# A change to a kernel

A Trainium2 kernel in Tile for eight cores. Each change is traced through the code before it is run; then its result is given, and at the end why.

## The inputs

From the reference program:

~~~python
kernel_name = 'mk_cond_seq_d2_seqx_r2_1871d7'
~~~

The reference program's inputs, by name, type and shape, before any split over the cores:

~~~text
x: bfloat16 [8, 512, 576]
cond_1152: bfloat16 [8, 576]
L0_cond_W_qkv: bfloat16 [576, 1728]
L0_cond_b_qkv: bfloat16 [1728]
L0_cond_W_proj: bfloat16 [576, 576]
L0_cond_b_proj: bfloat16 [576]
L0_cond_W_fc1: bfloat16 [576, 2304]
L0_cond_b_fc1: bfloat16 [2304]
L0_cond_W_fc2: bfloat16 [2304, 576]
L0_cond_b_fc2: bfloat16 [576]
L0_cond_W_ada: bfloat16 [576, 3456]
L0_cond_b_ada: bfloat16 [3456]
L1_cond_P: bfloat16 [576, 64]
L1_cond_W: bfloat16 [2016, 576]
L1_cond_b: bfloat16 [2016]
~~~

## The kernel

This version passes the check below. Lines that stand in the diff are not repeated here, as marked.

~~~python
import numpy as np
import concourse.bass as bass
from concourse import mybir
from concourse.libnrt import (
    PhysicalAddress,
    get_dma_mask_from_physical,
    logical_to_physical_core_id,
)
BF = mybir.dt.bfloat16
F32 = mybir.dt.float32
U32 = mybir.dt.uint32
ALU = mybir.AluOpType
ACT = mybir.ActivationFunctionType
L, C, H, D, FF, R = 512, 576, 16, 36, 2304, 64
NV = 2016
EPS = 1e-6
def input_shard_spec():
    return {
        "x": (("core_a", "core_b", "hbm"), None, None),
        "cond_1152": (("core_a", "core_b", "hbm"), None),
    }
def _kw(j):
    return 128 if j < 4 else 64
def _kb(j):
    return 128 if j < 4 else 65
def kernel(tc, ins, outs):
    nc = tc.nc
    V, S, G, T = nc.vector, nc.scalar, nc.gpsimd, nc.tensor
    x, c = ins["x"], ins["cond_1152"]
# ... lines 30 to 41 stand in the diff
            "WadaB": "i", "W1": "i", "gath2": "i", "qkd": "j", "gath0": "j", "WadaA": "k", "gath1": "k"}
    with (
        tc.sbuf_pool(name="w", bufs=1) as wp,
        tc.sbuf_pool(name="s2", bufs=2) as s2,
        tc.sbuf_pool(name="qr", bufs=2) as qp,
        tc.psum_pool(name="pa", bufs=2) as pa,
        tc.psum_pool(name="pb", bufs=1) as pb,
        tc.tile_pool(name="dr", bufs=1, space=bass.MemoryType.DRAM) as dp,
    ):
        def wt(shape, dt, name):
# ... lines 52 to 58 stand in the diff
        Wqkv = wt([128, 5, 3 * C], BF, "Wqkv")
        Wpr = wt([128, 5, C], BF, "Wpr")
        b2b = wt([128, C], BF, "b2b")
        P = wt([128, 5, R], BF, "P")
        WL = wt([126, 16, C], BF, "WL")
        bL = wt([126, 16], BF, "bL")
        def load_w(t, w, b, c0, c1, o, eng):
            n = c1 - c0
            eng.dma_start(out=t[:, 0:4, o:o + n], in_=w[0:512, c0:c1].rearrange("(k p) c -> p k c", p=128))
            eng.dma_start(out=t[0:64, 4, o:o + n], in_=w[512:576, c0:c1])
            eng.dma_start(out=t[64:65, 4, o:o + n], in_=b[c0:c1].rearrange("(o c) -> o c", o=1))
        wada, bada = ins["L0_cond_W_ada"], ins["L0_cond_b_ada"]
        wqkv, bqkv = ins["L0_cond_W_qkv"], ins["L0_cond_b_qkv"]
        Pd = ins["L1_cond_P"]
        SPO = {mybir.EngineType.SP}
        with tc.manual_schedule(engines=SPO):
            for i in range(2):
# ... lines 76 to 82 stand in the diff
            load_w(Wqkv, wqkv, bqkv, 0, C, 0, nc.sync)
            load_w(Wqkv, wqkv, bqkv, C, 2 * C, C, nc.sync)
            load_w(Wqkv, wqkv, bqkv, 2 * C, 3 * C, 2 * C, nc.sync)
        def bg_loads():
            wl = ins["L1_cond_W"].rearrange("(p t) c -> p t c", t=16)
            for s_ in range(4):
                load_w(WadaB, wada, bada, (2 + s_) * C, (3 + s_) * C, s_ * C, nc.sync)
                yield
            load_w(Wpr, ins["L0_cond_W_proj"], ins["L0_cond_b_proj"], 0, C, 0, nc.sync)
            nc.sync.dma_start(out=off_s[:], in_=offs_d[:, :])
            yield
            nc.sync.dma_start(out=bL[:], in_=ins["L1_cond_b"].rearrange("(p t) -> p t", t=16))
            for s_ in range(4):
                nc.sync.dma_start(out=WL[:, 4 * s_:4 * s_ + 4, :], in_=wl[:, 4 * s_:4 * s_ + 4, :])
                yield
            nc.sync.dma_start(out=b2b[:], in_=ins["L0_cond_b_fc2"].rearrange("(o c) -> o c", o=1).broadcast_to([128, C]))
            yield
        idf = con[:, 0:128]
# ... lines 101 to 117 stand in the diff
        pcol = pb.tile([128, 5], F32, name="pcol", tag="qr")
        V.memset(pcol[:, 4:5], 0.0)
        for j in range(5):
            T.matmul(pcol[0:_kw(j), j:j + 1], lhsT=crow[0:1, j * 128:j * 128 + _kw(j)], rhs=ones_b[0:1, 0:1], start=True, stop=True)
        S.activation(sce[:], pcol[:], ACT.Exp, scale=-1.0)
        V.tensor_scalar(sce[:], sce[:], 1.0, None, ALU.add)
        V.reciprocal(sce[:], sce[:])
        V.tensor_tensor(scF[:], pcol[:], sce[:], ALU.mult)
        V.tensor_copy(scT[:], scF[:])
        V.memset(scT[64:65, 4:5], 1.0)
        scB = wt([128, 5, 128], BF, "scB")
        G.tensor_copy(scB[:], scT[:, :, None].broadcast_to([128, 5, 128]))
# ... lines 130 to 136 stand in the diff
                    T.matmul(pt[0:w, j:j + 1], lhsT=W_[0:_kb(k), k, o_ + j * 128:o_ + j * 128 + w],
                             rhs=scT[0:_kb(k), k:k + 1], start=(k == 0), stop=(k == 4))
            if s in (1, 4):
                V.tensor_scalar(ada[:, s, 0:4], pt[:, 0:4], 1.0, None, ALU.add)
                V.tensor_scalar(ada[0:64, s, 4:5], pt[0:64, 4:5], 1.0, None, ALU.add)
            else:
                V.tensor_copy(ada[:, s, 0:4], pt[:, 0:4])
                V.tensor_copy(ada[0:64, s, 4:5], pt[0:64, 4:5])
        def halves(ap):
            return ap.rearrange("p (n c) -> p n c", n=2)
# ... lines 147 to 158 stand in the diff
        CP = 640
        hT = wt([128, 5, L], BF, "hT")
        oT = wt([128, 4, 5, 128], BF, "oT")
        h2T = wt([128, 5, L], BF, "h2T")
        for t in (hT, h2T):
            G.memset(t[64:65, 4, :], 1.0)
        st = wt([128, 8, 2, 6], F32, "st")
        mv = wt([128, 8, 2], F32, "mv")
        rs = wt([128, 8], F32, "rs")
        def ln_rows(dst, src, t0, nt, sl):
            for t in range(t0, t0 + nt):
                for g in range(2):
# ... lines 171 to 178 stand in the diff
            for j in range(5):
# ... lines 180 to 186 stand in the diff
                else:
                    V.tensor_scalar(dst[0:w, j, t0 * 128:(t0 + nt) * 128], pt[0:w, 0:nt * 128],
                                    ada[0:w, s_sc, j:j + 1], ada[0:w, s_sh, j:j + 1], ALU.mult, ALU.add)
# ... lines 190 to 269 stand in the diff
                V.tensor_scalar(sg[:], sg[:], -1.0, None, ALU.add)
                break
# ... lines 272 to 297 stand in the diff
            with tc.manual_schedule(engines=SPO):
                for sec in range(2):
                    for h in range(H):
                        r0 = sec * C + 36 * h
                        a, b = max(r0, m * 128), min(r0 + 36, (m + 1) * 128)
                        if a < b:
                            p = 64 * (h % 2) + a - r0
                            eng = nc.sync if nd % 2 else nc.gpsimd
# ... lines 306 to 351 stand in the diff
        gm = ada_row(5, "gm")
        V.tensor_tensor(b2b[:], b2b[:], gm[:], ALU.mult)
        W2 = wt([128, 18, C], BF, "W2")
        W1 = wt([128, 5, FF], BF, "W1")
        with tc.manual_schedule(engines=SPO):
            nc.sync.dma_start(out=W2[:], in_=ins["L0_cond_W_fc2"].rearrange("(k p) c -> p k c", p=128))
# ... lines 358 to 370 stand in the diff
            V.tensor_tensor_reduce(out=vj[:], in0=WL[:, t, :], in1=scs[:], scale=1.0, scalar=0.0, op0=ALU.mult, op1=ALU.add,
                                   accum_out=v[:, t:t + 1])
        V.tensor_tensor(v[:], v[:], bL[:], ALU.add)
        vd = dp.tile([64 + NV + 64, 1], F32, name="vd")
        zz = wt([1, 64], F32, "zz")
        G.memset(zz[:], 0.0)
# ... lines 377 to 423 stand in the diff
        def proj(t0, nt):
# ... lines 425 to 438 stand in the diff
            mod_T(h2T, xh2, t0, nt, 4, 3)
        proj(0, 2)
        proj(2, 2)
        gT = wt([128, 18, L], BF, "gT")
        def fc1(t0, nt):
            a, b = t0 * 128, (t0 + nt) * 128
            for m in range(0, 18, 2):
                p1 = pa.tile([128, 2, HQ], F32, name="pf1", tag="mm")
                for i in range(2):
                    for k in range(5):
                        T.matmul(p1[:, i, :], lhsT=W1[0:_kb(k), k, (m + i) * 128:(m + i + 1) * 128], rhs=h2T[0:_kb(k), k, a:b],
                                 start=(k == 0), stop=(k == 4))
                S.activation(gT[:, m:m + 2, a:b], p1[:], ACT.Gelu_apprx_tanh)
        fc1(0, 2)
        fc1(2, 2)
        x3 = wt([128, 4, CP], BF, "x3")
        G.memset(x3[:, :, C:CP], 0.0)
        ob = wt([128, 4, C], BF, "ob")
        x3T = wt([128, 4, 5, 128], BF, "x3T")
        zT = wt([64, 4, 128], BF, "zT")
        for t in range(4):
            ts = slice(t * 128, (t + 1) * 128)
            pf = pa.tile([128, 2, 512], F32, name="pf2", tag="ss")
            for n in range(2):
                for k in range(18):
                    T.matmul(pf[:, n, 0:288], lhsT=gT[:, k, ts], rhs=W2[:, k, n * 288:(n + 1) * 288], start=(k == 0), stop=(k == 17))
            V.tensor_tensor(halves(x3[:, t, 0:C]), pf[:, :, 0:288], halves(gm[:]), ALU.mult)
# ... lines 466 to 472 stand in the diff
                T.matmul(pz[:], lhsT=U[0:_kw(j), j, :], rhs=x3T[0:_kw(j), t, j, :], start=(j == 0), stop=(j == 4))
            V.tensor_copy(zT[:, t, :], pz[:])
            for n in range(2):
                cs = slice(n * 288, (n + 1) * 288)
                pr = pa.tile([128, 512], F32, name="pr", tag="mm")
                T.matmul(pr[:, 0:288], lhsT=zT[:, t, :], rhs=Gf[:, cs], start=True, stop=True)
                V.tensor_tensor(ob[:, t, cs], pr[:, 0:288], x3[:, t, cs], ALU.add)
        gath0 = wt([128, 7, C], BF, "gath0")
        gath1 = wt([128, 7, C], BF, "gath1")
        gath2 = wt([128, 2, 7, C], BF, "gath2")
        gath = [gath0[:], gath1[:], gath2[:, 0], gath2[:, 1]]
        with tc.collective(replica_groups=[list(range(8))], shared_outs=[gath0[:], gath1[:], gath2[:]], sems=4) as cc:
            for t in range(4):
                for arm in tc.SwitchCoreId([mybir.EngineType.Pool, mybir.EngineType.SP]):
                    rank = arm.logical % 8
                    root = logical_to_physical_core_id(arm.logical - rank, arm.node_id_4, trn_type="TRN2")
                    if rank == 0:
                        if t == 0:
                            cc.wait_entry_barrier(synchronizes=[gath0[:], gath1[:], gath2[:]])
                        total = 0
                        for r in range(1, 8):
                            src = logical_to_physical_core_id(arm.logical + r, arm.node_id_4, trn_type="TRN2")
                            total += bin(get_dma_mask_from_physical(src, root)).count("1")
                        nc.sync.dma_start(out=out[0, t * 128:(t + 1) * 128, :], in_=ob[:, t, :])
                        cc.wait_inc(cc.sems[t], total, acquire=[gath[t]])
                        nc.sync.dma_start(out=out[1:8, t * 128:(t + 1) * 128, :].rearrange("b p c -> p b c"), in_=gath[t])
                    else:
                        pa_ = PhysicalAddress.from_phys(root, node_id=arm.node_id_4)
                        cc.remote_dma(gath[t][:, rank - 1, :], ob[:, t, :], remote_sem=cc.sems[t],
                                      pid=pa_.pnc, routing_id=pa_.rid, dma_engine_mask=get_dma_mask_from_physical(arm.pa.phys, root))
~~~

## The check

Each version is built for the chip and then run in the instruction-level simulator with its race detector on. The run must end, and the outputs must be finite and agree with the reference within bounds. A version can fail by a data race, a semaphore race, a deadlock, NaN or inf, wrong values, a read of memory that it has not written, or a refusal by the build. The simulator fills memory that was never written with NaN and refuses most reads of bytes that still belong to an earlier tile. Tile gives a tile its slot at its first write; tiles of one tag take their slots in the order in which the code first writes them, while other ready work may be reordered; a deadlock over slots is found when the kernel is built.

## Change 1, to the kernel above

~~~diff
--- before.py
+++ after.py
@@ -30,12 +30,11 @@
     out = outs[0]
     eye = np.eye(128, dtype=np.float32)
     iu = np.triu(np.ones((64, 64), np.float32), 1)
-    consts = np.zeros((128, 128 + 64 * 3), np.float32)
+    consts = np.zeros((128, 256), np.float32)
     consts[:, :128] = eye
     consts[:64, 128:192] = iu
     consts[:64, 192:256] = iu + 0.5 * np.eye(64)
-    consts[:64, 256:320] = 1.5 * np.eye(64)
-    consts_d = nc.inline_tensor(consts, "consts_f")
+    consts_d = nc.inline_tensor(consts.astype(mybir.dt.np(BF)), "consts_f")
     offs = np.array([[64 + i * 63 - i * (i - 1) // 2 - i - 1] for i in range(64)], np.uint32)
     offs_d = nc.inline_tensor(offs, "offs_c")
     TAGS = {"hT": "a", "x3T": "a", "WL": "g", "gT": "g", "Wqkv": "h", "W2": "h",
@@ -52,7 +51,8 @@
             return wp.tile(shape, dt, name=name, tag=TAGS.get(name, name))
         xt = wt([128, 4, C], BF, "xt")
         crow = wt([1, C], BF, "crow")
-        con = wt([128, 320], F32, "con")
+        conb = wt([128, 256], BF, "conb")
+        con = wt([128, 256], F32, "con")
         off_s = wt([64, 1], U32, "off_s")
         WadaA = wt([128, 5, 2 * C], BF, "WadaA")
         WadaB = wt([128, 5, 4 * C], BF, "WadaB")
@@ -76,7 +76,7 @@
                 nc.sync.dma_start(out=xt[:, 2 * i:2 * i + 2, :], in_=x[0, 256 * i:256 * i + 256, :].rearrange("(t p) c -> p t c", p=128))
                 if i == 0:
                     nc.sync.dma_start(out=crow[:], in_=c[:, :])
-            nc.sync.dma_start(out=con[:], in_=consts_d[:, :])
+            nc.sync.dma_start(out=conb[:], in_=consts_d[:, :])
             nc.sync.dma_start(out=P[:, 0:4, :], in_=Pd[0:512, :].rearrange("(k p) c -> p k c", p=128))
             nc.sync.dma_start(out=P[0:64, 4, :], in_=Pd[512:576, :])
             load_w(WadaA, wada, bada, 0, 2 * C, 0, nc.sync)
@@ -101,17 +101,18 @@
         id64 = con[0:64, 0:64]
         mSU = con[0:64, 128:192]
         mN = con[0:64, 192:256]
-        I15 = con[0:64, 256:320]
+        V.tensor_copy(con[:], conb[:])
+        idb = conb[:, 0:128]
         ones_b = wt([128, 128], BF, "ones_b")
         G.memset(ones_b[:], 1.0)
         ones_f = wt([128, 128], F32, "ones_f")
         G.memset(ones_f[:], 1.0)
         epst = wt([128, 1], F32, "epst")
         G.memset(epst[:], EPS)
+        mhalf = wt([128, 4], F32, "mhalf")
+        G.memset(mhalf[:], -0.5)
         warm = wt([128, 1], F32, "warm")
-        S.activation(warm[:], epst[:], ACT.Ln)
-        idb = wt([128, 128], BF, "idb")
-        G.tensor_copy(idb[:], idf)
+        S.activation(warm[:], epst[:], ACT.Exp)
         scT = wt([128, 5], BF, "scT")
         scF = wt([128, 5], F32, "scF")
         sce = wt([128, 5], F32, "sce")
@@ -130,7 +131,7 @@
         ada = wt([128, 6, 5], F32, "ada")
         def ada_col(s):
             W_, o_ = (WadaA, s * C) if s < 2 else (WadaB, (s - 2) * C)
-            pt = pb.tile([128, 5], F32, name="pada", tag="qr")
+            pt = pa.tile([128, 5], F32, name="pada", tag="mm")
             for j in range(5):
                 w = _kw(j)
                 for k in range(5):
@@ -147,12 +148,12 @@
         def ada_row(s, name):
             g = wt([128, C], BF, name)
             o_ = (s - 2) * C
-            pt = pa.tile([128, 2, 512], F32, name="pgr", tag="ss")
             for n in range(2):
+                pt = pa.tile([128, 512], F32, name="pgr", tag="mm")
                 for k in range(5):
-                    T.matmul(pt[:, n, 0:288], lhsT=scB[0:_kb(k), k, :],
+                    T.matmul(pt[:, 0:288], lhsT=scB[0:_kb(k), k, :],
                              rhs=WadaB[0:_kb(k), k, o_ + n * 288:o_ + (n + 1) * 288], start=(k == 0), stop=(k == 4))
-            S.activation(halves(g[:]), pt[:, :, 0:288], ACT.Copy)
+                V.tensor_copy(g[:, n * 288:(n + 1) * 288], pt[:, 0:288])
             return g
         ada_col(0)
         ada_col(1)
@@ -171,8 +172,8 @@
                     V.bn_stats(st[:, sl + t, g, :], src[:, t, g * 288:(g + 1) * 288])
                 V.bn_aggr(mv[:, sl + t, :], st[:, sl + t, :, :])
             a, b = sl + t0, sl + t0 + nt
-            S.activation(rs[:, a:b], mv[:, a:b, 1], ACT.Ln, bias=epst[:])
-            S.activation(rs[:, a:b], rs[:, a:b], ACT.Exp, scale=-0.5)
+            V.tensor_scalar(rs[:, a:b], mv[:, a:b, 1], EPS, None, ALU.add)
+            G.tensor_tensor(rs[:, a:b], rs[:, a:b], mhalf[:, 0:nt], ALU.pow)
             for t in range(t0, t0 + nt):
                 V.tensor_scalar(dst[:, t, :], src[:, t, :], mv[:, sl + t, 0:1], rs[:, sl + t:sl + t + 1], ALU.subtract, ALU.mult)
         def mod_T(dst, src, t0, nt, s_sc, s_sh):
@@ -180,7 +181,7 @@
                 w = _kw(j)
                 pt = pa.tile([128, L], BF, name="ptr", tag="mm")
                 for t in range(nt):
-                    T.transpose(pt[0:w, t * 128:(t + 1) * 128], src[:, t0 + t, j * 128:j * 128 + w], idb[:])
+                    T.transpose(pt[0:w, t * 128:(t + 1) * 128], src[:, t0 + t, j * 128:j * 128 + w], idb)
                 if j % 2:
                     S.activation(dst[0:w, j, t0 * 128:(t0 + nt) * 128], pt[0:w, 0:nt * 128], ACT.Identity,
                                  scale=ada[0:w, s_sc, j:j + 1], bias=ada[0:w, s_sh, j:j + 1])
@@ -190,80 +191,83 @@
         xh = wt([128, 4, C], BF, "xh")
         ln_rows(xh, xt, 0, 4, 0)
         mod_T(hT, xh, 0, 4, 1, 0)
-        def sq(name, dt=F32):
-            return qp.tile([64, 64], dt, name=name)
-        def mm64(lhsT, rhs, name):
-            pt = pb.tile([64, 64], F32, name=name, tag="qr")
-            T.matmul(pt[:], lhsT=lhsT, rhs=rhs, start=True, stop=True)
-            return pt
-        def tr64(src, name):
-            pt = pb.tile([64, 64], F32, name=name, tag="qr")
-            T.transpose(pt[:], src, id64)
-            return pt
+        pads = {}
+        def pad(name, n=1, bufs=2):
+            if name not in pads:
+                pads[name] = [0, []]
+                for b in range(bufs):
+                    t = wp.tile([128, n, 128], F32, name="%s_%d" % (name, b))
+                    G.memset(t[:], 0.0)
+                    pads[name][1].append(t)
+            e = pads[name]
+            e[0] += 1
+            return e[1][e[0] % len(e[1])]
+        for nm, n, bufs in (("Gram", 1, 1), ("Wb", 2, 2), ("t1", 1, 1), ("ct", 1, 1), ("Us", 1, 1), ("LT", 1, 1)):
+            pad(nm, n, bufs)
+        PT = wt([128, 640], F32, "PT")
+        G.memset(PT[:], 0.0)
+        def q(t, i=0):
+            return t[0:64, i, 0:64]
+        def mmq(out, lt, li, rt, ri):
+            T.matmul(out, lhsT=lt[:, li, :], rhs=rt[:, ri, 0:64], start=True, stop=True)
+        def psq(name, n=1):
+            return pb.tile([128, n, 64], F32, name=name, tag="qr")
         Pf = wt([128, 5, R], F32, "Pf")
         G.tensor_copy(Pf[:, 0:4, :], P[:, 0:4, :])
         G.tensor_copy(Pf[0:64, 4, :], P[0:64, 4, :])
-        PT = wt([64, C], F32, "PT")
+        pG = pb.tile([64, 64], F32, name="pG", tag="qr")
+        for j in range(5):
+            T.matmul(pG[:], lhsT=Pf[0:_kw(j), j, :], rhs=Pf[0:_kw(j), j, :], start=(j == 0), stop=(j == 4))
+        Gm = pad("Gram")
+        V.tensor_copy(q(Gm), pG[:])
         for j0, j1 in ((0, 4), (4, 5)):
             pt = pb.tile([64, 512], F32, name="ppt", tag="qr")
             n = sum(_kw(j) for j in range(j0, j1))
             for j in range(j0, j1):
                 w = _kw(j)
                 T.transpose(pt[:, (j - j0) * 128:(j - j0) * 128 + w], Pf[0:w, j, :], idf[0:w, 0:w])
-            V.tensor_copy(PT[:, j0 * 128:j0 * 128 + n], pt[:, 0:n])
-        pG = pb.tile([64, 64], F32, name="pG", tag="qr")
-        for j in range(5):
-            T.matmul(pG[:], lhsT=Pf[0:_kw(j), j, :], rhs=Pf[0:_kw(j), j, :], start=(j == 0), stop=(j == 4))
-        Gm = wt([64, 64], F32, "Gram")
-        V.tensor_copy(Gm[:], pG[:])
+            S.activation(PT[0:64, j0 * 128:j0 * 128 + n], pt[:, 0:n], ACT.Copy)
         jk = wt([64, 64], F32, "jk")
         dg = wt([64, 1], F32, "dg")
-        V.tensor_tensor(jk[:], Gm[:], id64, ALU.mult)
-        V.tensor_reduce(dg[:], jk[:], mybir.AxisListType.X, ALU.add)
-        S.activation(dg[:], dg[:], ACT.Ln)
-        S.activation(dg[:], dg[:], ACT.Exp, scale=-0.5)
-        Wb = qp.tile([64, 2, 64], F32, name="Wb")
-        V.tensor_scalar(Wb[:, 0, :], id64, dg[:], None, ALU.mult)
-        V.tensor_scalar(Wb[:, 1, :], id64, dg[:], None, ALU.mult)
-        Wm, Wt_ = Wb[:, 0, :], Wb[:, 1, :]
+        V.tensor_tensor_reduce(out=jk[:], in0=q(Gm), in1=id64, scale=1.0, scalar=0.0, op0=ALU.mult, op1=ALU.add, accum_out=dg[:])
+        G.tensor_tensor(dg[:], dg[:], mhalf[0:64, 0:1], ALU.pow)
+        Wb = pad("Wb")
+        V.tensor_scalar(q(Wb, 0), id64, dg[:], None, ALU.mult)
+        V.tensor_scalar(q(Wb, 1), id64, dg[:], None, ALU.mult)
         for it in range(7):
-            p1 = mm64(Gm[:], Wt_, "p1")
-            t1 = sq("t1")
-            V.tensor_copy(t1[:], p1[:])
-            p2 = mm64(Wt_, t1[:], "p2")
-            ct = sq("ct")
-            V.tensor_tensor(ct[:], p2[:], mN, ALU.mult)
-            pw = pb.tile([64, 2, 64], F32, name="pw", tag="qr")
-            T.matmul(pw[:, 0, :], lhsT=ct[:], rhs=Wm, start=True, stop=True)
-            T.matmul(pw[:, 1, :], lhsT=Wm, rhs=ct[:], start=True, stop=True)
-            Wn = qp.tile([64, 2, 64], F32, name="Wb")
-            V.scalar_tensor_tensor(Wn[:], Wb[:], 1.5, pw[:], ALU.mult, ALU.subtract)
+            p1 = psq("p1")
+            mmq(p1[:, 0], Gm, 0, Wb, 1)
+            t1 = pad("t1")
+            V.tensor_copy(q(t1), p1[0:64, 0])
+            p2 = psq("p2")
+            mmq(p2[:, 0], Wb, 1, t1, 0)
+            ct = pad("ct")
+            V.tensor_tensor(q(ct), p2[0:64, 0], mN, ALU.mult)
+            pw = psq("pw", 2)
+            mmq(pw[:, 0], ct, 0, Wb, 0)
+            mmq(pw[:, 1], Wb, 0, ct, 0)
+            Wn = pad("Wb")
+            V.scalar_tensor_tensor(Wn[0:64, :, 0:64], Wb[0:64, :, 0:64], 1.5, pw[0:64], ALU.mult, ALU.subtract)
             Wb = Wn
-            Wm, Wt_ = Wb[:, 0, :], Wb[:, 1, :]
         U = wt([128, 5, R], BF, "U")
         Q1 = wt([64, 2, 64], F32, "Q1")
         UT = wt([64, C], BF, "UT")
-        pu = pb.tile([128, 512], F32, name="pu", tag="qr")
-        T.matmul(pu[0:64, 448:512], lhsT=Wt_, rhs=PT[:, 0:64], start=True, stop=True)
+        pu = pb.tile([128, 6, 64], F32, name="pu", tag="qr")
+        T.matmul(pu[:, 5], lhsT=Wb[:, 1, :], rhs=PT[:, 0:64], start=True, stop=True)
         for j in range(5):
-            w = _kw(j)
-            T.matmul(pu[0:w, j * 64:(j + 1) * 64], lhsT=PT[:, j * 128:j * 128 + w], rhs=Wt_, start=True, stop=True)
-        V.tensor_copy(Q1[:, 0, :], pu[0:64, 0:64])
-        V.tensor_copy(Q1[:, 1, :], pu[0:64, 448:512])
-        V.tensor_copy(U[:, 0:4, :], pu[:, 0:256].rearrange("p (k r) -> p k r", k=4))
-        V.tensor_copy(U[0:64, 4, :], pu[0:64, 256:320])
-        for n in range(2):
-            put = pb.tile([64, 512], F32, name="put", tag="qr")
-            T.matmul(put[:, 0:288], lhsT=Wt_, rhs=PT[:, n * 288:(n + 1) * 288], start=True, stop=True)
-            V.tensor_copy(UT[:, n * 288:(n + 1) * 288], put[:, 0:288])
+            T.matmul(pu[:, j], lhsT=PT[:, j * 128:(j + 1) * 128], rhs=Wb[:, 1, 0:64], start=True, stop=True)
+        V.tensor_copy(Q1[:], pu[0:64, 0:6:5, :])
+        V.tensor_copy(U[:], pu[:, 0:5, :])
+        put = pb.tile([64, 640], BF, name="put", tag="qr")
+        for j in range(5):
+            T.transpose(put[:, j * 128:(j + 1) * 128], U[:, j, :], idb)
+        V.tensor_copy(UT[:], put[:, 0:C])
         VV = Q1
         sg = None
         NSW = 12
         for it in range(NSW + 1):
-            jj = sq("jj")
             d = qp.tile([64, 1], F32, name="d")
-            V.tensor_tensor(jj[:], VV[:, 0, :], id64, ALU.mult)
-            V.tensor_reduce(d[:], jj[:], mybir.AxisListType.X, ALU.add)
+            V.tensor_tensor_reduce(out=jk[:], in0=VV[:, 0, :], in1=id64, scale=1.0, scalar=0.0, op0=ALU.mult, op1=ALU.add, accum_out=d[:])
             sg = qp.tile([64, 1], F32, name="sg")
             V.tensor_scalar(sg[:], d[:], 0.0, 2.0, ALU.is_ge, ALU.mult)
             if it == NSW:
@@ -272,26 +276,27 @@
             u = qp.tile([64, 1], F32, name="u")
             V.scalar_tensor_tensor(u[:], sg[:], -1.0, d[:], ALU.add, ALU.add)
             V.reciprocal(u[:], u[:])
-            Us = sq("Us")
-            V.scalar_tensor_tensor(Us[:], VV[:, 0, :], u[:], mSU, ALU.mult, ALU.mult)
-            LT = sq("LT")
-            G.tensor_tensor(LT[:], VV[:, 1, :], mSU, ALU.mult)
-            pv2 = pb.tile([64, 2, 64], F32, name="pv2", tag="qr")
-            T.matmul(pv2[:, 0, :], lhsT=LT[:], rhs=Us[:], start=True, stop=True)
-            T.matmul(pv2[:, 1, :], lhsT=Us[:], rhs=LT[:], start=True, stop=True)
+            Us, LT = pad("Us"), pad("LT")
+            V.scalar_tensor_tensor(q(Us), VV[:, 0, :], u[:], mSU, ALU.mult, ALU.mult)
+            G.tensor_tensor(q(LT), VV[:, 1, :], mSU, ALU.mult)
+            pv2 = psq("pv2", 2)
+            mmq(pv2[:, 0], LT, 0, Us, 0)
+            mmq(pv2[:, 1], Us, 0, LT, 0)
             VV = qp.tile([64, 2, 64], F32, name="VV")
-            V.tensor_tensor(VV[:], Q1[:], pv2[:], ALU.subtract)
+            V.tensor_tensor(VV[:], Q1[:], pv2[0:64], ALU.subtract)
         qkd = wt([128, 9, L], BF, "qkd")
+        nd = 0
         qkp = [wt([128, 8, L], BF, "qp"), wt([128, 8, L], BF, "kp")]
         done = set()
         sent = set()
         nd = 0
         bg = bg_loads()
-        for i, m in enumerate((0, 1, 4, 5, 6, 2, 7, 3, 8)):
+        def qk_chunk(m, on_act):
+            nonlocal nd
             pq = pa.tile([128, L], F32, name="pq", tag="mm")
             for k in range(5):
                 T.matmul(pq[:], lhsT=Wqkv[0:_kb(k), k, m * 128:(m + 1) * 128], rhs=hT[0:_kb(k), k, :], start=(k == 0), stop=(k == 4))
-            if i % 2 and i < 4:
+            if on_act:
                 S.activation(qkd[:, m, :], pq[:], ACT.Copy)
             else:
                 V.tensor_copy(qkd[:, m, :], pq[:])
@@ -306,46 +311,62 @@
                             nd += 1
                             eng.dma_start(out=qkp[sec][p:p + b - a, h // 2, :], in_=qkd[a - m * 128:b - m * 128, m, :])
                 next(bg, None)
-        with tc.manual_schedule(engines=SPO):
-            for _ in bg:
-                pass
         va = wt([128, 4, H, 37], BF, "va")
         G.memset(va[:, :, :, 36:37], 1.0)
-        for t in range(4):
-            pv = pa.tile([128, 2, 512], F32, name="pv", tag="ss")
+        def v_tile(t):
             for n in range(2):
+                pv = pa.tile([128, 512], F32, name="pv", tag="mm")
                 for k in range(5):
-                    T.matmul(pv[:, n, 0:288], lhsT=hT[0:_kb(k), k, t * 128:(t + 1) * 128],
+                    T.matmul(pv[:, 0:288], lhsT=hT[0:_kb(k), k, t * 128:(t + 1) * 128],
                              rhs=Wqkv[0:_kb(k), k, 2 * C + n * 288:2 * C + (n + 1) * 288], start=(k == 0), stop=(k == 4))
-            V.tensor_copy(va[:, t, :, 0:36].rearrange("p (n h) d -> p n h d", n=2),
-                          pv[:, :, 0:288].rearrange("p n (h d) -> p n h d", d=36))
+                V.tensor_copy(va[:, t, 8 * n:8 * n + 8, 0:36], pv[:, 0:288].rearrange("p (h d) -> p h d", d=36))
         o = wt([128, 4, CP], BF, "o")
         G.memset(o[:, :, C:CP], 1.0)
         qT, kT = qkp
         HQ = 256
-        def attention(hf):
+        pTs = {}
+        def scores(hf, hp):
             q0 = hf * HQ
-            for hp in range(8):
-                pT = s2.tile([128, 2, 2, 2, HQ], BF, name="pT")
-                for kk in range(2):
-                    ps = pa.tile([128, 2, 2, HQ], F32, name="ps", tag="ss")
-                    for i in range(2):
-                        kt = 2 * kk + i
-                        for e in range(2):
-                            T.matmul(ps[:, e, i, :], lhsT=kT[64 * e:64 * e + 36, hp, kt * 128:(kt + 1) * 128],
-                                     rhs=qT[64 * e:64 * e + 36, hp, q0:q0 + HQ], start=True, stop=True)
-                    S.activation(pT[:, kk], ps[:], ACT.Exp, scale=1.0 / 6.0)
-                po = pb.tile([128, 2, 2, 37], F32, name="po")
-                for qt in range(2):
+            pT = s2.tile([128, 2, 2, 2, HQ], BF, name="pT", bufs=3)
+            pTs[hf, hp] = pT
+            for kk in range(2):
+                ps = pa.tile([128, 2, 2, HQ], F32, name="ps", tag="ss")
+                for i in range(2):
+                    kt = 2 * kk + i
                     for e in range(2):
-                        for kt in range(4):
-                            T.matmul(po[:, qt, e, :], lhsT=pT[:, kt // 2, e, kt % 2, qt * 128:(qt + 1) * 128],
-                                     rhs=va[:, kt, 2 * hp + e, :], start=(kt == 0), stop=(kt == 3))
-                rc = s2.tile([128, 2, 2, 1], F32, name="rc")
-                V.reciprocal(rc[:], po[:, :, :, 36:37])
-                V.tensor_tensor(o[:, 2 * hf:2 * hf + 2, hp * 72:(hp + 1) * 72].rearrange("p t (e d) -> p t e d", e=2),
-                                po[:, :, :, 0:36], rc[:].broadcast_to([128, 2, 2, 36]), ALU.mult)
-        attention(0)
+                        T.matmul(ps[:, e, i, :], lhsT=kT[64 * e:64 * e + 36, hp, kt * 128:(kt + 1) * 128],
+                                 rhs=qT[64 * e:64 * e + 36, hp, q0:q0 + HQ], start=True, stop=True)
+                S.activation(pT[:, kk], ps[:], ACT.Exp, scale=1.0 / 6.0)
+        def values(hf, hp):
+            pT = pTs.pop((hf, hp))
+            po = pb.tile([128, 2, 2, 37], F32, name="po")
+            for qt in range(2):
+                for e in range(2):
+                    for kt in range(4):
+                        T.matmul(po[:, qt, e, :], lhsT=pT[:, kt // 2, e, kt % 2, qt * 128:(qt + 1) * 128],
+                                 rhs=va[:, kt, 2 * hp + e, :], start=(kt == 0), stop=(kt == 3))
+            rc = s2.tile([128, 2, 2, 1], F32, name="rc")
+            V.reciprocal(rc[:], po[:, :, :, 36:37])
+            V.tensor_tensor(o[:, 2 * hf:2 * hf + 2, hp * 72:(hp + 1) * 72].rearrange("p t (e d) -> p t e d", e=2),
+                            po[:, :, :, 0:36], rc[:].broadcast_to([128, 2, 2, 36]), ALU.mult)
+        qk_chunk(0, True)
+        qk_chunk(4, False)
+        qk_chunk(5, True)
+        scores(0, 0)
+        qk_chunk(1, False)
+        scores(0, 1)
+        for t in range(4):
+            v_tile(t)
+        values(0, 0)
+        for hp, m in ((2, 6), (3, 2), (4, 7), (5, 3), (6, 8), (7, None)):
+            if m is not None:
+                qk_chunk(m, False)
+            scores(0, hp)
+            values(0, hp - 1)
+        with tc.manual_schedule(engines=SPO):
+            for _ in bg:
+                pass
+        values(0, 7)
         ada_col(3)
         ada_col(4)
         ga = ada_row(2, "ga")
@@ -358,13 +379,14 @@
             load_w(W1, ins["L0_cond_W_fc1"], ins["L0_cond_b_fc1"], 0, FF, 0, nc.sync)
         scd = wt([128, C], F32, "scd")
         scs = wt([126, C], F32, "scs")
-        psc = pa.tile([128, 2, 512], F32, name="psc", tag="ss")
-        for j in range(5):
-            w = _kw(j)
-            V.tensor_scalar(scd[0:w, j * 128:j * 128 + w], idf[0:w, 0:w], scF[0:w, j:j + 1], None, ALU.mult)
-            T.matmul(psc[0:126, j // 4, (j % 4) * 128:(j % 4) * 128 + w], lhsT=ones_f[0:w, 0:126], rhs=scd[0:w, j * 128:j * 128 + w], start=True, stop=True)
-        S.activation(scs[:, 0:512], psc[0:126, 0, :], ACT.Copy)
-        S.activation(scs[:, 512:576], psc[0:126, 1, 0:64], ACT.Copy)
+        for j0, j1 in ((0, 4), (4, 5)):
+            psc = pa.tile([128, 512], F32, name="psc", tag="mm")
+            for j in range(j0, j1):
+                w = _kw(j)
+                V.tensor_scalar(scd[0:w, j * 128:j * 128 + w], idf[0:w, 0:w], scF[0:w, j:j + 1], None, ALU.mult)
+                T.matmul(psc[:, (j - j0) * 128:(j - j0) * 128 + w], lhsT=ones_f[0:w, :], rhs=scd[0:w, j * 128:j * 128 + w], start=True, stop=True)
+            n = sum(_kw(j) for j in range(j0, j1))
+            V.tensor_copy(scs[:, j0 * 128:j0 * 128 + n], psc[0:126, 0:n])
         v = wt([126, 16], F32, "v")
         vj = wt([126, C], F32, "vj")
         for t in range(16):
@@ -377,47 +399,56 @@
         nc.sync.dma_start(out=vd[0:64, :].rearrange("n o -> o n"), in_=zz[:])
         nc.sync.dma_start(out=vd[64 + NV:, :].rearrange("n o -> o n"), in_=zz[:])
         nc.sync.dma_start(out=vd[64:64 + NV, :].rearrange("(p t) o -> p (t o)", t=16), in_=v[:])
-        Au = wt([64, 64], F32, "Au")
-        G.indirect_dma_start(out=Au[:], out_offset=None, in_=vd[:, :],
+        Au = pad("Au", 1, 1)
+        B, N, Zs = pad("B", 1, 1), pad("N", 1, 1), pad("Zs", 1, 1)
+        EF = pad("EF", 2)
+        Ar = wt([64, 64], F32, "Ar")
+        G.indirect_dma_start(out=Ar[:], out_offset=None, in_=vd[:, :],
                              in_offset=bass.IndirectOffsetOnAxis(ap=off_s[:, 0:1], axis=0))
         SC = 2.0 ** -10
-        V.scalar_tensor_tensor(Au[:], Au[:], SC, mSU, ALU.mult, ALU.mult)
-        pAT = tr64(Au[:], "pAT")
-        B = wt([64, 64], F32, "B")
-        V.tensor_tensor(B[:], Au[:], pAT[:], ALU.subtract)
-        N = wt([64, 64], F32, "N")
-        V.tensor_copy(N[:], mm64(B[:], B[:], "pN")[:])
-        pN2 = mm64(N[:], N[:], "pN2")
+        V.scalar_tensor_tensor(q(Au), Ar[:], SC, mSU, ALU.mult, ALU.mult)
+        pAT = pb.tile([128, 128], F32, name="pAT", tag="qr")
+        T.transpose(pAT[:], Au[:, 0, :], idf)
+        V.tensor_tensor(q(B), q(Au), pAT[0:64, 0:64], ALU.subtract)
+        pN = psq("pN")
+        mmq(pN[:, 0], B, 0, B, 0)
+        V.tensor_copy(q(N), pN[0:64, 0])
+        pN2 = psq("pN2")
+        mmq(pN2[:, 0], N, 0, N, 0)
         N2 = wt([64, 64], F32, "N2")
-        V.tensor_copy(N2[:], pN2[:])
+        V.tensor_copy(N2[:], pN2[0:64, 0])
         ev = wt([64, 64], F32, "ev")
-        Zs = wt([64, 64], F32, "Zs")
         V.tensor_scalar(ev[:], N2[:], 1.0 / 24, None, ALU.mult)
-        V.scalar_tensor_tensor(ev[:], N[:], -0.5, ev[:], ALU.mult, ALU.add)
-        V.tensor_scalar(Zs[:], N2[:], 1.0 / 120, None, ALU.mult)
-        V.scalar_tensor_tensor(Zs[:], N[:], -1.0 / 6, Zs[:], ALU.mult, ALU.add)
-        V.tensor_tensor(Zs[:], Zs[:], id64, ALU.add)
-        pod = mm64(B[:], Zs[:], "pod")
-        EF = qp.tile([64, 2, 64], F32, name="EF")
-        V.tensor_tensor(EF[:, 0, :], ev[:], pod[:], ALU.subtract)
-        V.tensor_tensor(EF[:, 1, :], ev[:], pod[:], ALU.add)
+        V.scalar_tensor_tensor(ev[:], q(N), -0.5, ev[:], ALU.mult, ALU.add)
+        V.tensor_scalar(q(Zs), N2[:], 1.0 / 120, None, ALU.mult)
+        V.scalar_tensor_tensor(q(Zs), q(N), -1.0 / 6, q(Zs), ALU.mult, ALU.add)
+        V.tensor_tensor(q(Zs), q(Zs), id64, ALU.add)
+        pod = psq("pod")
+        mmq(pod[:, 0], B, 0, Zs, 0)
+        V.tensor_tensor(q(EF, 0), ev[:], pod[0:64, 0], ALU.subtract)
+        V.tensor_tensor(q(EF, 1), ev[:], pod[0:64, 0], ALU.add)
         for it in range(10):
-            pe = pb.tile([64, 2, 64], F32, name="pe", tag="qr")
-            T.matmul(pe[:, 0, :], lhsT=EF[:, 1, :], rhs=EF[:, 0, :], start=True, stop=True)
-            T.matmul(pe[:, 1, :], lhsT=EF[:, 0, :], rhs=EF[:, 1, :], start=True, stop=True)
-            E2 = qp.tile([64, 2, 64], F32, name="EF")
-            V.scalar_tensor_tensor(E2[:], EF[:], 2.0, pe[:], ALU.mult, ALU.add)
+            pe = psq("pe", 2)
+            mmq(pe[:, 0], EF, 1, EF, 0)
+            mmq(pe[:, 1], EF, 0, EF, 1)
+            E2 = pad("EF")
+            V.scalar_tensor_tensor(E2[0:64, :, 0:64], EF[0:64, :, 0:64], 2.0, pe[0:64], ALU.mult, ALU.add)
             EF = E2
         UTs = wt([64, C], BF, "UTs")
         V.tensor_scalar(UTs[:], UT[:], sg[:], None, ALU.mult)
         Fs = wt([64, 64], BF, "Fs")
-        V.tensor_copy(Fs[:], EF[:, 1, :])
+        V.tensor_copy(Fs[:], q(EF, 1))
         Gf = wt([64, C], BF, "Gf")
-        pg = pa.tile([128, 2, 512], F32, name="pg", tag="ss")
         for n in range(2):
-            T.matmul(pg[0:64, n, 0:288], lhsT=Fs[:], rhs=UTs[:, n * 288:(n + 1) * 288], start=True, stop=True)
-        V.tensor_scalar(halves(Gf[:]), pg[0:64, :, 0:288], sg[:], None, ALU.mult)
-        attention(1)
+            cs = slice(n * 288, (n + 1) * 288)
+            pg = pb.tile([64, 512], F32, name="pg", tag="qr")
+            T.matmul(pg[:, 0:288], lhsT=Fs[:], rhs=UTs[:, cs], start=True, stop=True)
+            V.tensor_scalar(Gf[:, cs], pg[:, 0:288], sg[:], None, ALU.mult)
+        scores(1, 0)
+        for hp in range(1, 8):
+            scores(1, hp)
+            values(1, hp - 1)
+        values(1, 7)
         x2 = wt([128, 4, C], BF, "x2")
         x2p = wt([128, 4, C], BF, "x2p")
         xh2 = wt([128, 4, C], BF, "xh2")
@@ -425,14 +456,15 @@
             for t in range(t0, t0 + nt):
                 pt = pa.tile([128, 5, 128], BF, name="pot", tag="mm")
                 for j in range(5):
-                    T.transpose(pt[:, j, :], o[:, t, j * 128:(j + 1) * 128], idb[:])
+                    T.transpose(pt[:, j, :], o[:, t, j * 128:(j + 1) * 128], idb)
                 S.activation(oT[:, t], pt[:], ACT.Copy)
-                pp = pa.tile([128, 2, 512], F32, name="pp", tag="ss")
                 for n in range(2):
+                    cs = slice(n * 288, (n + 1) * 288)
+                    pp = pa.tile([128, 512], F32, name="pp", tag="mm")
                     for k in range(5):
-                        T.matmul(pp[:, n, 0:288], lhsT=oT[0:_kb(k), t, k, :], rhs=Wpr[0:_kb(k), k, n * 288:(n + 1) * 288],
+                        T.matmul(pp[:, 0:288], lhsT=oT[0:_kb(k), t, k, :], rhs=Wpr[0:_kb(k), k, cs],
                                  start=(k == 0), stop=(k == 4))
-                V.tensor_tensor(halves(x2[:, t, :]), pp[:, :, 0:288], halves(ga[:]), ALU.mult)
+                    V.tensor_tensor(x2[:, t, cs], pp[:, 0:288], ga[:, cs], ALU.mult)
                 V.tensor_tensor(x2[:, t, :], x2[:, t, :], xt[:, t, :], ALU.add)
                 V.tensor_tensor(x2p[:, t, :], x2[:, t, :], b2b[:], ALU.add)
             ln_rows(xh2, x2, t0, nt, 4)
@@ -466,7 +498,7 @@
             V.tensor_tensor(x3[:, t, 0:C], x3[:, t, 0:C], x2p[:, t, :], ALU.add)
             pt = pa.tile([128, 5, 128], BF, name="px", tag="mm")
             for j in range(5):
-                T.transpose(pt[:, j, :], x3[:, t, j * 128:(j + 1) * 128], idb[:])
+                T.transpose(pt[:, j, :], x3[:, t, j * 128:(j + 1) * 128], idb)
             S.activation(x3T[:, t], pt[:], ACT.Copy)
             pz = pa.tile([64, 128], F32, name="pz", tag="mm")
             for j in range(5):
~~~

### Trace

1. The hunks, in diff order:
   - Constants become bf16 `conb` [128,256] plus an fp32 copy `con`; `I15` goes and `idb` becomes an AP of `conb`.
   - `mhalf` is added, and `warm` uses Exp.
   - `pada` moves from `qr` to `mm`; `pgr` becomes one bank in `mm`.
   - `ln_rows` uses `ALU.pow` on GpSimd.
   - `pad` makes zeroed 128-wide squares; the Gram, Newton, U, sweep and exponential steps use them.
   - `qk_chunk`, `v_tile`, `scores` and `values` replace the chunk loop and `attention`; `pT` has bufs=3.
   - `psc`, `pg`, `pp` become one-bank tiles.

2. Constants. `iu`, `iu + 0.5*eye` and `eye` hold only 0, 0.5 and 1, which bf16 holds exactly. `V.tensor_copy(con[:], conb[:])` precedes the reads of `id64`, `mSU`, `mN` and `idf`. Does anything still use `I15`? No line does; the factor is the immediate 1.5. `idb` without `[:]` is already an AP, and every printed transpose that used `idb[:]` is changed.

3. `ln_rows`: variance plus `EPS` into `rs[:, a:b]`, then `G.tensor_tensor(..., mhalf[:, 0:nt], ALU.pow)`. nt is 4 or 2, and `mhalf` is 4 wide and memset to -0.5. All operands are in SBUF, as GpSimd requires. The base is positive. The Trainium skill does not say whether GpSimd takes pow, so that point rests on the builder.

4. `pad` rotation. The first `pad("Wb",2,2)` makes two tiles and sets the count to 1. The starting `Wb` has count 2, slot 0; trip 0 `Wn` has count 3, slot 1; trip 1 count 4, slot 0; trip 6 count 9, slot 1. Input and output always differ. `EF` starts at count 1, slot 1; trip 0 uses slot 0, trip 9 (count 11) slot 1. Single-slot names always give index 0; Tile orders the rewrite of `t1` after its matmul read. Names such as `Wb_0` are distinct, and the older `sq` likewise passed only a name.

5. Is any padded byte unwritten? `G.memset(t[:], 0.0)` covers 128x128, and writes go only to `[0:64, i, 0:64]`. `mmq` contracts 128 rows with rows 64-127 zero, giving the old 64x64 result and zeros below. `PT` [128,640] is memset, then columns 0:512 and 512:576 of rows 0:64 are filled. At j=4 columns 576:640 are zero.

6. `pu` [128,6,64] fp32 is 1536 bytes, in one bank. Six single matmuls with `start=True` clear bits, not data, and none accumulates. `pu[0:64, 0:6:5, :]` picks blocks 0 and 5, the old pair. `U` is written in full, its last block's lower half zero. `put` is bf16, 1280 bytes; each transpose takes [128,64] to [64,128], and `put[:, 0:C]` is fully written. Rows are even in length and contiguous, so two-slot writes land in place.

7. Does `scores` read heads not yet sent? hp=0 needs q rows 0-71 (chunk 0) and k rows 576-647 (chunks 4, 5): issued. hp=1 needs chunks 0, 1 and 5. hp=2 needs 1, 5, 6; hp=3 needs 1, 2, 6; hp=4 needs 2, 6, 7; hp=5 needs 2, 3, 7; hp=6 needs 3, 7, 8; hp=7 needs 3, 4, 8. Each pair's last chunk is issued just before it or earlier. `nonlocal nd` finds the binding in `kernel`.

8. Slots. PSUM: `mm` two banks, `ss` 2 x 2, `qr` 1, `po` 1, total 8. At most two `pT` are live against three slots. Does the new order trap a tag? Every `mm` tile is evacuated by a copy needing no later `mm` tile. Nine `next(bg)` calls and the drain issue all ten background steps before `ada_col(3)`; `W2` follows the last `Wqkv` read in `qk_chunk`/`v_tile`, and `W1` follows `ada_row(5)`. No cycle appears.

9. Exponential part. `Ar` is gathered, then masked into `q(Au)`. The full 128x128 transpose reads zeros outside. `mmq(B, B)`, `mmq(N, N)`, `mmq(B, Zs)` and the two `EF` products keep the old operands. Each vector instruction has at most one PSUM input. `psc` is filled on 128 partitions and read on 126; chunk (4,5) copies 64 columns.

10. Space: pads and the third `pT` grow it. Bytes per partition, rounded to 32:
   - Shared tags a, g, h, i, j, k: 5120+18432+20736+23040+9216+11520 = 88064.
   - `xt`, `crow`, `conb`, `con`, `off_s`, `Wpr`, `b2b`, `P`, `bL`: 14912, giving 102976.
   - `ones_b` to `ada`: 2368; `gm`, `ga`: 2304; `oT`, `h2T`, `st`, `mv`, `rs`: 10720; `xh`: 4608. Running 122976.
   - Pads: 4608+2048+2048 = 8704, giving 131680.
   - `PT`, `Pf`, `jk`, `dg`, `U`, `Q1`, `UT`: 6432; `qp` pool: 1216. Running 139328.
   - `qp`/`kp` 16384, `va` 4736, `o` 5120, `pT` 12288, `rc` 64: 177920.
   - `scd`, `scs`, `vj`, `v`, `zz`, `Ar`, `N2`, `ev`, `UTs`, `Fs`, `Gf`: 10432, giving 188352.
   - `x2`, `x2p`, `xh2` 13824; `x3` 5120; `ob` 4608; `zT` 1024: 212928.

11. The Trainium skill puts the usable space at about 208 KiB, 224 less 16 of descriptor scratch: 212992 bytes. The sum lies 64 bytes below. The older version comes to 205472. It fits as counted, but any extra reservation over 64 bytes would break it; no printed line makes one.

12. Remaining reads: `scores(1, …)` and `values(1, …)` pair correctly, ending with `values(1, 7)` before `proj`. `pg` uses `qr` after `pe` is consumed. `pp` per half is multiplied into `x2[:, t, cs]` by `ga[:, cs]`. The remote section is untouched.

13. No value, ordering or shape fault was found. The riskiest new read is the full-width pad read by PE, closed by `G.memset(t[:], 0.0)`. The remaining risks are both build refusals: SBUF space at 64 bytes of slack, and pow on GpSimd. The forecast is a pass, tempered by the thin margin.

Verdict before the run: it passes the check (chance of passing: 72 in 100).

### Result

The version was refused by the build.

~~~text
ValueError: Not enough space for pool "qr" with 1.1875 kb per partition, max_allocated=0 in MemoryType.SB. There was 1.09375 kb per partition left
Pool allocated at kernel.py:60
~~~

## Trying a fix

The SBUF pool `qr` needs 1.1875 KiB, 1216 bytes: two slots each of `d`, `sg`, `u` and `VV`. Only 1.09375 KiB, 1120 bytes, was left, so 96 bytes are missing. Step 10's total less `qr` is 211712 for the pools `w` and `s2`; with 1120 that makes 212832, or 160 bytes less than step 11's 212992. Step 11 took the margin of 64 bytes as real; what holds the 160 the message does not show. The change set it off by raising the total from 205472 to 212928, mainly through the `pad` squares, the wider `PT` and `bufs=3` on `pT`. A repair has to free at least 96 bytes. `crow` is last read by the `pcol` matmuls, long before `Gf` is first written, and each takes 1152 bytes. One shared tag keeps every part of the change.

~~~diff
--- before.py
+++ after.py
@@ -39,5 +39,6 @@
     offs_d = nc.inline_tensor(offs, "offs_c")
     TAGS = {"hT": "a", "x3T": "a", "WL": "g", "gT": "g", "Wqkv": "h", "W2": "h",
-            "WadaB": "i", "W1": "i", "gath2": "i", "qkd": "j", "gath0": "j", "WadaA": "k", "gath1": "k"}
+            "WadaB": "i", "W1": "i", "gath2": "i", "qkd": "j", "gath0": "j", "WadaA": "k", "gath1": "k",
+            "crow": "l", "Gf": "l"}
     with (
         tc.sbuf_pool(name="w", bufs=1) as wp,
~~~

Sharing one 1152-byte slot turns a shortage of 96 bytes into a margin of 1056. `Gf` waits only for the `pcol` matmuls, which depend on nothing that `Gf` feeds, so no slot cycle arises. The partition counts differ, but the slot is sized per partition. The allocation refusal may have hidden a later fault, such as pow on GpSimd, a scheduling deadlock or a race; the trace found none, so a pass is likely. Chance of passing: 80 in 100.

The patched version passed the check.

The run confirms that the shared slot frees enough space and that `pow` on GpSimd builds and passes; the patched version was not run on a chip. The patch cures the refusal and keeps the whole change. `Gf` gains a wait on `crow`'s last use, done long before. "mainly through" is false of `PT`: it adds 256 bytes, against 7424 from the pads (8704 less the 1280 of the five squares that they replace in pool `w`) and 4096 from `pT`. `UTs`, also 1152 bytes, could have shared with `crow` instead.

## Why change 1 failed

The rule is a fixed space per partition: the Trainium skill's page on SBUF gives about 208 KiB usable on trn2, and every separate tag holds its slots as long as its pool is open, here the whole kernel, however short its tiles live. Before the change the printed tiles stood 7360 bytes below the room that the build had. The change adds 7456: its smaller `qr` pool gives back 4608, which does not pay for the rest.

On a chip. The build refuses this version, so no program exists and nothing reaches a chip.

The trace in hindsight. Step 11 went wrong at "It fits as counted"; "The sum lies 64 bytes below" is true of 212992 but not of the room that the build had. The sum in step 10 recounts correctly to 212928, and the older 205472 is right too. What was assumed is that the limit is exactly 212992, while the skill's figure is "≈208 KiB usable".

Step 11 itself noted that a reservation over 64 bytes would break the build, yet step 13 forecast a pass. Growth that ends 64 bytes under an approximate limit, with `crow` and `Gf` in separate slots, was printed evidence for ranking the refusal first.

The other risk in step 13, pow on GpSimd, is not a build fault: the patched version keeps that line and passed.

To carry over. When a change adds padded tiles and extra buffers and the per-partition sum lands within a few hundred bytes of the approximate 208 KiB, treat a build refusal as the likely result. Look for tiles with disjoint lifetimes that still hold separate tags.
